# A change to a kernel

A Trainium2 kernel in raw Bass. Each change is traced through the code before it is run; then its result is given, and at the end why.

## The inputs

The reference program's inputs, by name, type and shape:

~~~text
x: float32 [3125, 256]
src: int32 [103125]
dst: int32 [103125]
edge_attr_8: float32 [103125, 8]
edge_weight: float32 [103125]
L0_gnn_Wq: float32 [256, 256]
L0_gnn_Wk: float32 [256, 256]
L0_gnn_Wv: float32 [256, 256]
L0_gnn_Wo: float32 [256, 256]
L0_ffn_router_w1: float32 [256, 128]
L0_ffn_router_b1: float32 [128]
L0_ffn_router_w2: float32 [128, 6]
L0_ffn_router_b2: float32 [6]
L0_ffn_expert_w1: float32 [6, 256, 256]
L0_ffn_expert_b1: float32 [6, 256]
L0_ffn_expert_w2: float32 [6, 256, 256]
L0_ffn_expert_b2: float32 [6, 256]
L0_ffn_expert_w3: float32 [6, 256, 256]
L0_ffn_expert_b3: float32 [6, 256]
L1_gnn_weight: float32 [256, 256]
L1_gnn_attn_l: float32 [4, 64]
L1_gnn_attn_r: float32 [4, 64]
L1_ffn_Wr: float32 [256, 8]
L1_ffn_br: float32 [8]
L1_ffn_W1: float32 [8, 256, 256]
L1_ffn_b1: float32 [8, 256]
L1_ffn_g1: float32 [8, 256]
L1_ffn_be1: float32 [8, 256]
L1_ffn_m1: float32 [8, 256]
L1_ffn_v1: float32 [8, 256]
L1_ffn_W2: float32 [8, 256, 256]
L1_ffn_b2: float32 [8, 256]
L1_ffn_g2: float32 [8, 256]
L1_ffn_be2: float32 [8, 256]
L1_ffn_m2: float32 [8, 256]
L1_ffn_v2: float32 [8, 256]
L1_ffn_Wo: float32 [8, 256, 256]
L1_ffn_bo: float32 [8, 256]
L2_gnn_W: float32 [2, 128, 256]
L2_gnn_b: float32 [2, 128]
L2_gnn_a: float32 [2, 256]
L2_ffn_weight: float32 [256, 256]
L2_ffn_bias: float32 [256]
L3_gnn_W: float32 [256, 256]
L3_gnn_b: float32 [256]
L3_ffn_gamma: float32 [256]
L3_ffn_beta: float32 [256]
L3_ffn_Wr: float32 [256, 8]
L3_ffn_br: float32 [8]
L3_ffn_W1: float32 [8, 256, 512]
L3_ffn_b1: float32 [8, 512]
L3_ffn_W2: float32 [8, 512, 256]
L3_ffn_b2: float32 [8, 256]
~~~

## The kernel

This version passes the check below. Parts that the changes do not touch are left out, as marked.

~~~python
import concourse.bass as bass
from concourse import mybir
from contextlib import ExitStack
fp32 = mybir.dt.float32
i32 = mybir.dt.int32
bf16 = mybir.dt.bfloat16
ALU = mybir.AluOpType
ACT = mybir.ActivationFunctionType
AX = mybir.AxisListType
P = 128
N = 3125
F = 256
E = 103125
TILES = -(-N // P)
NP = TILES * P
GROUP = 5
# ... lines 17 to 22 left out
    def sb(self, name, shape, dt=fp32):
        return self.ctx.enter_context(self.nc.sbuf_tensor(f"{self.name}_{name}", shape, dt))
    def ps(self, name, shape, dt=fp32):
        return self.ctx.enter_context(self.nc.psum_tensor(f"{self.name}_{name}", shape, dt))
    def sem(self, name):
        self.sems.append(self.nc.alloc_semaphore(f"{self.name}_{name}"))
        return self.sems[-1]
# ... lines 30 to 32 left out
def rows(dram, g, n):
    return dram[bass.ds(g * n, n), :].rearrange("(t p) d -> p t d", p=P)
# ... lines 35 to 37 left out
    return bass.IndirectOffsetOnAxis(ap=ap, axis=0)
# ... lines 39 to 41 left out
    row = rows_to.shape[2] if rows_to is not None else sum(o.shape[1] for o in out_drams)
# ... lines 43 to 46 left out
        ident = s.sb("ident", [P, P])
        w = s.sb("w", [P, 2, row])
        bias = s.sb("bias", [P, row]) if bias_dram is not None else None
# ... lines 50 to 59 left out
        prod = s.sb("prod", [P, F]) if dots else None
        og = [s.sb(f"og{v}", [P, GROUP, row]) for v in range(2)] if rows_to is None else None
        tp = s.ps("tp", [P, 3 * 512])
        po = [s.ps(f"po{i}", [P, 1024]) for i in range(2)]
# ... lines 64 to 70 left out
        const_loaded = s.sem("const_loaded")
# ... lines 72 to 81 left out
        tile_out = s.sem("tile_out")
        stored = [s.sem(f"stored{v}") for v in range(2)]
# ... lines 84 to 281 left out
MIX = 4
def moe_phase(nc, name, ident_dram, left, right, x_dram, mixed_dram, out_dram, router, gate, w1, hidden_act, w2, w3, b3,
              beside, inner_norm=None):
    Ex, _, H = w1.shape
    MB = H // P
    deep = w2 is not None
    KC = 2 if deep else MB
    halves = [(0, 3), (3, GROUP)]
# ... lines 290 to 292 left out
        ident = s.sb("ident", [P, P])
# ... lines 294 to 316 left out
        score = s.sb("score", [P, TILES, MIX])
# ... lines 318 to 331 left out
        acc = s.sb("acc", [P, GROUP, F])
        before = s.sb("before", [P, Ex, Ex])
# ... lines 334 to 340 left out
        total = s.sb("total", [P, TILES])
        if gate != "softmax":
            sel = s.sb("sel", [P, TILES, Ex])
            over = s.sb("over", [P, TILES, Ex, Ex])
# ... lines 345 to 349 left out
        const_loaded = s.sem("const_loaded")
# ... lines 351 to 380 left out
        stored = s.sem("stored")
# ... lines 382 to 708 left out
PAIR = 2 * P
REGION = NP + PAIR
SLABS = 3
ROW = F + 4
TARGET_ROW, CHOICE, AHEAD, SHARE = F, F + 1, F + 2, F + 3
def sparse_moe_phase(nc, name, ident_dram, before_dram, x_dram, out_dram, sorted_dram, router, gate, w1, act_1, b1,
                     w2, b2, w3, b3, inner_norm=None, slab=None, clear=None):
    Ex, _, H = w1.shape
    MB = H // P
# ... lines 718 to 720 left out
    BLOCKS = TILES + Ex
# ... lines 722 to 727 left out
    with ExitStack() as ctx:
        s = Scope(nc, ctx, name)
        ident = s.sb("ident", [P, P])
# ... lines 731 to 766 left out
        prior = s.sb("prior", [P, Ex, Ex])
# ... lines 768 to 771 left out
        over_all = s.sb("over", [P, GROUP, Ex, Ex])
# ... lines 773 to 786 left out
        ends = s.sb("ends", [P, Ex])
        shift = s.sb("shift", [P, Ex])
        count = s.sb("count", [P, BLOCKS + 1], i32)
# ... lines 790 to 796 left out
        rows_of = s.sb("rows_of", [P, Ex], i32)
        total = s.sb("total", [P, 1], i32)
# ... lines 799 to 820 left out
        const_loaded = s.sem("const_loaded")
# ... lines 822 to 885 left out
        def blocks_of(eng, run, loaded=None):
# ... lines 887 to 903 left out
        with nc.Block() as block:
# ... lines 905 to 982 left out
                def wait_apart(sem, value):
                    pool.wait_ge(sem, value)
                    pool.sem_inc(pool_waited, 1)
# ... lines 986 to 1004 left out
            def _(act):
# ... lines 1006 to 1011 left out
                for step in range(PARTS + 1):
# ... lines 1013 to 1019 left out
                    if step < PARTS:
# ... lines 1021 to 1026 left out
                        if routed:
                            for i, (t0, t1) in enumerate(halves(step)):
                                act.wait_ge(router_hidden, HALVES[step] + i + 1)
                                act.activation(rh[:, t0 * P:t1 * P], pA[i][:, 0:(t1 - t0) * P], ACT.Relu,
                                               bias=rb1[:, 0:1]).then_inc(router_act, 1)
# ... lines 1032 to 1036 left out
                def run(e, b):
                    for j in range(HID):
                        act.wait_ge(hidden_product, b * HID + (j + 1))
                        if j < MB:
                            to, bias = h1[:, j, :], ha[:, e, j:j + 1]
                        else:
                            to, bias = h2[:, j - MB, :], hb[:, e, j - MB:j - MB + 1]
# ... lines 1044 to 1046 left out
            def _(pe):
# ... lines 1048 to 1124 left out
                def turn():
# ... lines 1126 to 1159 left out
            def _(dve):
                def norm(g):
# ... lines 1162 to 1164 left out
                    for i in range(norms):
                        of = x if i == 0 else xn
# ... lines 1167 to 1188 left out
                def choose(g):
                    mine, n = of_part(g), size(g)
                    wide, pairs = [P, n, Ex], [P, n, Ex, Ex]
                    z, z2, ex, top, both = (v[:, 0:n] for v in (z_all, z2_all, ex_all, top_all, both_all))
                    over, same, numbered = (v[:, 0:n] for v in (over_all, same_all, numbered_all))
# ... lines 1194 to 1403 left out
R = 8
SETS = 4
LAG = 2
SLOTS = 64
MAIN = SLOTS // R
ALL_TILES = TILES + 3
N_EXTRA, EXTRA_BASE = 0, 1
NODE, START, DEGREE, TARGET = 0, 1, 2, 3
EDGE_ROWS = -(-E // P)
BUCKETS = P
HEADS = 8
HD = F // HEADS
MSG = HEADS * (HD + 1)
STATE = MSG + HEADS
EDGE = 1 + HEADS
BIG = 1e30
SCALE = float(HD) ** 0.5
ALL_BODIES = TILES * MAIN + 2 * SETS + SETS
def find_edges(nc, s, perm, edges_dram, edges):
# ... lines 1423 to 1433 left out
    def compute(dve, g):
# ... lines 1435 to 1445 left out
        bias = edges[:].bitcast(fp32)[:, mine, :, 1:EDGE]
# ... lines 1447 to 1450 left out
def front_phase(nc, name, a, ends_dram, keys_dram, order_dram, perm, counts, natural, place, main_bodies, edges, kv_dram,
                q_dram):
    with ExitStack() as ctx:
        s = Scope(nc, ctx, name)
        before = s.sb("before", [P, P])
# ... lines 1456 to 1459 left out
        ends = s.sb("ends", [P, EDGE_ROWS], i32)
# ... lines 1461 to 1465 left out
        row = s.sb("row", [P, TILES], i32)
# ... lines 1467 to 1476 left out
        keys = run[:].bitcast(i32).rearrange("p b k -> p (b k)").rearrange("p (k b) -> p k b", b=P)
        mine = s.sb("mine", [P, BUCKETS])
        total = s.sb("total", [P, BUCKETS])
# ... lines 1480 to 1489 left out
        ident = s.sb("ident", [P, P])
        w = s.sb("w", [P, 2, 3 * F])
        rows_in = [s.sb(f"rows_in{v}", [P, GROUP, F]) for v in range(2)]
        stats = s.sb("stats", [P, GROUP, 6])
        mv = s.sb("mv", [P, GROUP, 2])
        std = s.sb("std", [P, GROUP])
        rstd = s.sb("rstd", [P, GROUP])
# ... lines 1497 to 1503 stand in the diff
        po = [s.ps(f"po{v}", [P, 1024]) for v in range(2)]
        ends_loaded = s.sem("ends_loaded")
        before_loaded = s.sem("before_loaded")
        pool_set = s.sem("pool_set")
# ... lines 1508 to 1519 left out
        const_loaded = s.sem("const_loaded")
# ... lines 1521 to 1527 left out
        tile_out = s.sem("tile_out")
        stored = [s.sem(f"stored{v}") for v in range(2)]
# ... lines 1530 to 1532 left out
        with nc.Block() as block:
            @block.sync
            def _(sp):
                sp.dma_start(ends[:], across(ends_dram, EDGE_ROWS)).then_inc(ends_loaded, 16)
                def load(g):
                    sp.dma_start(rows_in[g % 2][:], rows(a["x"], g, GROUP * P)).then_inc(rows_loaded[g], 16)
                load(0)
                sp.dma_start(ident[:], a["ident"]).then_inc(const_loaded, 16)
                for at, m in enumerate((a["L0_gnn_Wk"], a["L0_gnn_Wv"], a["L0_gnn_Wq"])):
                    sp.dma_start(w[:, :, at * F:(at + 1) * F], m.rearrange("(k p) n -> p k n", p=P)).then_inc(const_loaded, 16)
# ... lines 1543 to 1550 left out
            def _(pool):
                pool.iota(node[:], [[P, ALL_TILES]], base=0, channel_multiplier=1)
                pool.iota(apart[:], [[-1, P]], base=0, channel_multiplier=1, allow_small_or_imprecise_dtypes=True)
                pool.iota(iota_bucket[:], [[1, BUCKETS]], base=0, channel_multiplier=0, allow_small_or_imprecise_dtypes=True)
# ... lines 1555 to 1560 stand in the diff
                pool.drain()
                pool.memset(again[:, :, 0:1], 0.0)
                pool.drain().then_inc(pool_set, 1)
                for k in range(TILES):
                    if k % GROUP == 0:
                        pool.wait_ge(row_ready, k // GROUP + 1)
                    pool.indirect_dma_start(out=keys[:, k, :], out_offset=None, in_=keys_dram,
                                            in_offset=rows_at(row[:, k:k + 1])).then_inc(keys_loaded[k // GROUP], 16)
# ... lines 1569 to 1574 left out
                pool.partition_all_reduce(most[:], degf[:], P, bass.bass_isa.ReduceOp.max).then_inc(most_ready, 1)
# ... lines 1576 to 1578 left out
            def _(act):
                def deviate(g):
                    act.wait_ge(var_ready, g + 1)
                    act.activation(std[:], mv[:, :, 1], ACT.Sqrt, bias=epsb[:, 0:1]).then_inc(std_ready, 1)
                def copy_turned(g):
# ... lines 1584 to 1586 left out
                    act.activation(xT[g % 2][:].rearrange("p t k n -> p (t k n)"), tp[:, 0:2 * GROUP * P],
                                   ACT.Copy).then_inc(xT_ready, 1)
                def take(g, t):
                    at = g * GROUP + t
# ... lines 1591 to 1597 stand in the diff
                deviate(1)
                for g in range(GROUPS):
                    take(g, 0)
                    take(g, 1)
# ... lines 1602 to 1606 left out
                        deviate(2)
                    if g == 2:
                        deviate(4)
# ... lines 1610 to 1617 stand in the diff
            def _(pe):
                def turn(g):
                    pe.wait_ge(xn_ready, g + 1)
                    if g >= 1:
                        pe.wait_ge(xT_ready, g)
                    for t in range(GROUP):
                        for k in range(2):
                            c = (t * 2 + k) * P
                            last = nc.tensor.transpose(tp[:, c:c + P], xn[g % 2][:, t, k * P:(k + 1) * P], ident[:])
                    last.then_inc(turned, 1)
                def product(g, t):
                    at = g * GROUP + t
                    if at >= 2:
                        pe.wait_ge(tile_out, at - 1)
# ... lines 1632 to 1647 left out
                pe.wait_ge(const_loaded, 64)
# ... lines 1649 to 1663 left out
            def _(dve):
# ... lines 1665 to 1672 left out
                def scale(g):
# ... lines 1674 to 1743 left out
                for g in range(GROUPS):
                    of = run[:, :, tiles_of(g)]
# ... lines 1746 to 1775 left out
                dve.tensor_scalar(main_bodies[:], bodies[:, 0:TILES], float(MAIN), None, ALU.min)
                dve.tensor_scalar(table[:, :, N_EXTRA], bodies[0:1, :], float(MAIN), 0.0, ALU.subtract, ALU.max)
# ... lines 1778 to 1787 left out
                scale(4)
                for g in range(GROUPS):
                    mark_unused(dve, g)
# ... lines 1791 to 1809 stand in the diff
        past = all_got[:].rearrange("p s r f -> p (s r f)")[:, 0:ALL_BODIES * TILES]\
# ... lines 1811 to 1867 stand in the diff
                def wait_apart(sem, value):
                    pool.wait_ge(sem, value)
                    pool.sem_inc(pool_waited, 1)
                wait_apart(plan_ready, 1)
# ... lines 1872 to 1942 stand in the diff
                    dve.tensor_scalar(groups[:], groups[:], SETS.bit_length() - 1, None, ALU.logical_shift_right)
                    dve.tensor_reduce(tile[:], past[:], AX.X, ALU.add)
                    dve.drain()
                    dve.tensor_tensor(past[:], past[:], over(main_bodies[:], every, "p (a t) -> p a t", a=1), ALU.mult)
                    dve.drain()
                    dve.tensor_reduce(turn[:], past[:], AX.X, ALU.add)
# ... lines 1949 to 2013 stand in the diff
        edge = s.sb("edge", [P, 1], i32)
# ... lines 2015 to 2022 stand in the diff
        record_ready = s.sem("record_ready")
        own_loaded = s.sem("own_loaded")
        state_loaded = s.sem("state_loaded")
# ... lines 2026 to 2031 left out
        stored = s.sem("stored")
        pool_waited = s.sem("pool_waited")
        def slots(eng, body):
            total = eng.value_load(counts[0:1, (ALL_TILES - 1) * 2 + EXTRA_BASE:(ALL_TILES - 1) * 2 + EXTRA_BASE + 1],
                                   min_val=0, max_val=E)
            with eng.If(total > 0):
                with eng.Fori(0, TILES) as t:
# ... lines 2039 to 2042 left out
        with nc.Block() as block:
            @block.gpsimd
            def _(pool):
                def tile(t, n, base):
                    pool.wait_ge(record_ready, t + 1)
                    pool.sem_inc(pool_waited, 1)
                    pool.indirect_dma_start(out=own[:], out_offset=None, in_=q_dram,
                                            in_offset=rows_at(record[:, NODE:NODE + 1])).then_inc(own_loaded, 16)
                    pool.dma_start(state[:], state_dram[bass.ds(t * P, P), :]).then_inc(state_loaded, 16)
                    with pool.Fori(0, n * R) as i:
                        at = base * R + i + 1
                        pool.wait_ge(edge_ready, at)
                        pool.sem_inc(pool_waited, 1)
# ... lines 2056 to 2058 left out
                        pool.sem_inc(pool_waited, 1)
# ... lines 2060 to 2062 left out
                    pool.sem_inc(pool_waited, 1)
                    pool.dma_start(state_dram[bass.ds(t * P, P), :], state[:]).then_inc(stored, 16)
                    pool.wait_ge(stored, t * 16 + 16)
                slots(pool, tile)
            @block.scalar
            def _(act):
                def tile(t, n, base):
                    with act.Fori(0, n * R) as i:
                        at = base * R + i + 1
                        act.wait_ge(shifted, at)
                        act.activation(weight[:].rearrange("p a h -> p (a h)"), score[:].rearrange("p a h -> p (a h)"),
                                       ACT.Exp).then_inc(weight_ready, 1)
                slots(act, tile)
            @block.vector
            def _(dve):
                sums = state[:, 0:MSG].rearrange("p (h d) -> p h d", h=HEADS)
                peak = state[:, MSG:STATE]
                def over(ap, n):
                    return ap.rearrange("p (h a) -> p h a", a=1).to_broadcast([P, HEADS, n])
                def tile(t, n, base):
                    dve.tensor_copy(record[:].rearrange("p (a c) -> p a c", a=1), perm[:, bass.ds(t, 1), :])
# ... lines 2084 to 2090 left out
                    dve.tensor_scalar(edgef[:], edgef[:], float(SLOTS), None, ALU.add)
                    dve.drain()
                    with dve.Fori(0, n * R) as i:
                        at = base * R + i + 1
                        dve.tensor_scalar(edge[:], edgef[:], float(E), None, ALU.min)
                        dve.drain().then_inc(edge_ready, 1)
                        dve.tensor_tensor(taken[:], edgef[:], endf[:], ALU.is_lt)
                        dve.drain()
# ... lines 2099 to 2107 stand in the diff
                        dve.tensor_scalar(score[:, 0, :], score[:, 0, :], taken[:, 0:1], pen[:, 0:1], ALU.mult, ALU.add)
                        dve.drain()
                        dve.tensor_tensor(top[:], score[:, 0, :], peak, ALU.max)
                        dve.drain()
                        dve.tensor_tensor(score[:, 0, :], score[:, 0, :], top[:], ALU.subtract)
                        dve.tensor_tensor(score[:, 1, :], peak, top[:], ALU.subtract)
                        dve.drain().then_inc(shifted, 1)
                        dve.tensor_copy(peak, top[:])
# ... lines 2116 to 2127 stand in the diff
def own_rows(nc, s, loaded, state_dram, place, natural):
    raw = s.sb("raw", [P, TILES, STATE])
    degree = s.sb("degree", [P, TILES])
    inv = s.sb("inv", [P, GROUP, HEADS])
    def gather(pool):
        for k in range(TILES):
            pool.indirect_dma_start(out=raw[:, k, :], out_offset=None, in_=state_dram[0:NP, :],
                                    in_offset=rows_at(place[:, k:k + 1])).then_inc(loaded[k // GROUP], 16)
    def normalize(dve, g, to, ready):
# ... lines 2137 to 2139 left out
        sums = raw[:, g * GROUP:(g + 1) * GROUP, 0:MSG].rearrange("p t (h d) -> p t h d", h=HEADS)
        dve.reciprocal(inv[:], sums[:, :, :, HD])
# ... lines 2142 to 2151 left out
DENSE = 22
LATE = TILES - DENSE
# ... lines 2154 to 2157 left out
def find_slots(nc, s, natural, links_dram, slots, cell_at, cell_of):
    low, high, weight = slots[:, 0], slots[:, 1], slots[:, 2]
# ... lines 2160 to 2164 left out
    late = slice(DENSE, TILES)
# ... lines 2166 to 2170 left out
    source = s.sb("source", [P, LATE, SLOTS])
# ... lines 2172 to 2209 left out
    def find_cells(dve):
        wide = [P, LATE, SLOTS]
# ... lines 2212 to 2239 left out
def add_cells(s, tables, cell_at, cell_of, rounds):
    added = [[s.sem(f"cells_added{j}_{t}") for t in range(LATE)] for j in range(2)]
    pool_waited = s.sem("cells_waited")
    def run(pool):
        issued = [0, 0]
        for i, j in rounds:
            for t in range(LATE):
                if issued[j] > 0:
                    pool.wait_ge(added[j][t], issued[j] * 16)
                    pool.sem_inc(pool_waited, 1)
# ... lines 2250 to 2253 left out
        for j in range(2):
            for t in range(LATE):
                if issued[j] > 0:
                    pool.wait_ge(added[j][t], issued[j] * 16)
                    pool.sem_inc(pool_waited, 1)
    return run
def table_phase(nc, name, a, slots, count_rows, weight_slabs, xt_dram, left, right_rows, beside):
# ... lines 2261 to 2263 left out
    BOTH = 2 * TILES
    HALF = CHUNK // 2
    AHEAD = 4
    TURNS = -(-BOTH // CHUNK)
    with ExitStack() as ctx:
        s = Scope(nc, ctx, name)
        ident = s.sb("ident", [P, P])
# ... lines 2271 to 2289 left out
        const_loaded = s.sem("const_loaded")
# ... lines 2291 to 2309 left out
        with nc.Block() as block:
            @block.sync
            def _(sp):
                sp.dma_start(ident[:], a["ident"]).then_inc(const_loaded, 16)
# ... lines 2314 to 2342 left out
            def _(dve):
# ... lines 2344 to 2355 left out
                def build(i, v):
# ... lines 2357 to 2362 left out
                    for c in range(CHUNKS):
                        at = slice(c * CHUNK, (c + 1) * CHUNK)
                        to = spread[c % AHEAD]
# ... lines 2366 to 2404 left out
            def _(act):
                def read(i, v):
                    act.wait_ge(slab_stored, i * 16 + 16)
                    for c in range(CHUNKS):
                        act.wait_ge(pairs_summed, i * CHUNKS + (c + (AHEAD + 1)))
                        at = slice(c * CHUNK, (c + 1) * CHUNK)
                        of = p_pair[c % 2][:, :, 0:HALF * 2 * BOTH].rearrange("p b (r n) -> p n b r", r=HALF)
# ... lines 2412 to 2422 left out
def spill_phase(nc, name, perm, counts, src_dram, weight_dram, count_table, weight_table):
    with ExitStack() as ctx:
# ... lines 2425 to 2434 left out
        source = s.sb("source", [P, 1], i32)
        weight = s.sb("weight", [P, 1])
# ... lines 2437 to 2448 left out
        def slots(eng, body):
            total = eng.value_load(counts[0:1, (ALL_TILES - 1) * 2 + EXTRA_BASE:(ALL_TILES - 1) * 2 + EXTRA_BASE + 1],
                                   min_val=0, max_val=E)
# ... lines 2452 to 2522 left out
def edge_phase(nc, name, h, number, cells_of, x_dram, out_dram):
    HEADS = 2
    HD = F // HEADS
    C = HD + 1
    PER = 512 // C
    PASSES = 3
    BLOCKS = -(-TILES // PASSES)
    BANKS = -(-BLOCKS * HEADS // PER)
    passes = [(b, min(b + BLOCKS, TILES)) for b in range(0, TILES, BLOCKS)]
    with ExitStack() as ctx:
# ... lines 2533 to 2540 left out
        fade = s.sb("fade", [P, TILES, HEADS])
# ... lines 2542 to 2560 left out
        out_ready = s.sem("out_ready")
        stored = s.sem("stored")
        def rows_of(dram, b0, b1):
            return dram[b0 * P:b1 * P, :].rearrange("(k p) n -> p k n", p=P)
        with nc.Block() as block:
            @block.sync
            def _(sp):
                for n, (b0, b1) in enumerate(passes):
                    if n > 0:
                        sp.wait_ge(out_ready, n)
                        sp.dma_start(rows_of(out_dram, *passes[n - 1]), x[:, 0:passes[n - 1][1] - passes[n - 1][0], :])\
                            .then_inc(stored, 16)
                        sp.wait_ge(stored, 16 * n)
                    sp.dma_start(x[:, 0:b1 - b0, :], rows_of(x_dram, b0, b1)).then_inc(x_loaded, 16)
                sp.wait_ge(out_ready, PASSES)
                sp.dma_start(rows_of(out_dram, *passes[-1]), x[:, 0:passes[-1][1] - passes[-1][0], :]).then_inc(stored, 16)
                sp.wait_ge(stored, 16 * PASSES)
            @block.gpsimd
            def _(pool):
                pool.memset(zero[:], 0.0)
                pool.drain().then_inc(zero_set, 1)
                for k in range(GROUP):
                    pool.sem_inc(cell_used[k], 1)
                pool.sem_inc(exps_used, 2)
                pool.sem_inc(edge_used, 2)
            @block.scalar
            def _(act):
                act.activation(fade[:], h[:, :, F + HEADS:F + 2 * HEADS], ACT.Exp, scale=-0.2).then_inc(fade_ready, 1)
                act.wait_ge(rows_ready, 1)
                for n, (b0, b1) in enumerate(passes):
                    w = (b1 - b0) * P
                    with act.Fori(0, GROUPS) as g:
                        for k in range(GROUP):
# ... lines 2594 to 2596 left out
                            for v in range(HEADS):
                                act.wait_ge(exps_used, (g * GROUP + (n * TILES + k)) * HEADS + (v + 1))
                                act.activation(steep[v][:, 0:w], number[:, v, b0 * P:b1 * P], ACT.Exp, scale=-0.8,
                                               bias=minus[:, bass.ds(g * GROUP + k, 1), v]).then_inc(exps_ready, 1)
                    act.wait_ge(low_ready, n + 1)
                    act.activation(low[:, 0:(b1 - b0) * F], low[:, 0:(b1 - b0) * F], ACT.Exp).then_inc(low_exp, 1)
            @block.tensor
            def _(pe):
                pe.wait_ge(zero_set, 1)
                pe.wait_ge(rows_ready, 1)
                for n, (b0, b1) in enumerate(passes):
# ... lines 2608 to 2612 left out
                    with pe.Fori(0, GROUPS) as g:
                        for k in range(GROUP):
                            for v in range(HEADS):
                                pe.wait_ge(edge_ready, (g * GROUP + (n * TILES + k)) * HEADS + (v + 1))
                                of = edge[v]
                                for b in range(b1 - b0):
                                    unit = b * HEADS + v
                                    to = unit // PER * 512 + unit % PER * C
# ... lines 2621 to 2629 left out
            def _(dve):
# ... lines 2631 to 2653 left out
                for n, (b0, b1) in enumerate(passes):
# ... lines 2655 to 2682 left out
                    for u0, u1, of in parts(0, HD):
                        dve.tensor_tensor(value[:, u0:u1, :], of,
                                          inv[:, u0:u1].rearrange("p (u a) -> p u a", a=1).to_broadcast([P, u1 - u0, HD]),
                                          ALU.mult)
                    dve.drain().then_inc(sums_read, 1)
                    dve.tensor_scalar(low[:, 0:units * HD], vf, 0.0, None, ALU.min).then_inc(low_ready, 1)
# ... lines 2689 to 2691 left out
                    dve.scalar_tensor_tensor(xf, low[:, 0:units * HD], -1.0, xf, ALU.add, ALU.add)
                    dve.drain().then_inc(out_ready, 1)
def build_program(nc, a, out):
    def dram(name, shape, dt=fp32):
# ... lines 2696 to 2702 stand in the diff
    by_expert = dram("by_expert", (8 * REGION, ROW))
    count_table = dram("count_table", (TABLE_TILES * P * NP, 1))
    weight_table = dram("weight_table", (TABLE_TILES * P * NP, 1))
    count_rows = count_table.rearrange("(r c) a -> r (c a)", c=NP)
    weight_slabs = weight_table.rearrange("(t p n) a -> t p (n a)", p=P, n=NP)
    with nc.sbuf_tensor("perm", [P, ALL_TILES, 4], i32) as perm, \
            nc.sbuf_tensor("counts", [1, ALL_TILES * 2], i32) as counts, \
# ... lines 2710 to 2712 left out
        with nc.sbuf_tensor("edges", [P, TILES, SLOTS, EDGE], i32) as edges:
            front_phase(nc, "front", a, a["dst_ends"], a["dst_key"], order, perm, counts, natural, place, main_bodies, edges,
                        kv, q)
            attention_phase(nc, "gnn0", a, perm, main_bodies, edges, kv, q, state)
        overflow_phase(nc, "over", perm, counts, a["edges"], kv, q, state)
# ... lines 2718 to 2721 left out
        with nc.sbuf_tensor("cell_at", [P, 2, LATE, SLOTS], i32) as cell_at, \
# ... lines 2723 to 2725 left out
            with nc.sbuf_tensor("left", [P, TILES, F + 8], fp32) as left, \
                    nc.sbuf_tensor("right", [P, TILES, F + 8], fp32) as right:
                with nc.sbuf_tensor("slots", [P, 3, SLOT_TILES, SLOTS], fp32) as slots:
# ... lines 2729 to 2789 left out
~~~

## The check

Each version is built for the chip and then run in the instruction-level simulator with its race detector on. The run must end, and the outputs must be finite and agree with the reference within bounds. A version can fail by a data race, a semaphore race, a deadlock, NaN or inf, wrong values, a read of memory that it has not written, or a refusal by the build. The simulator fills memory that was never written with NaN and refuses most reads of bytes that still belong to an earlier tile.

## Change 1, to the kernel above

~~~diff
--- before.py
+++ after.py
@@ -1497,7 +1497,7 @@
         epsb = s.sb("epsb", [P, 1])
         xn = [s.sb(f"xn{v}", [P, GROUP, F]) for v in range(2)]
         xT = [s.sb(f"xT{v}", [P, GROUP, 2, P]) for v in range(2)]
-        og = [s.sb(f"og{v}", [P, GROUP, 3 * F]) for v in range(2)]
+        og = [s.sb(f"og{v}", [P, GROUP, 3 * MSG]) for v in range(2)]
         p_order = s.ps("p_order", [P, 512])
         p_next, p_count = p_order[:, 0:P], p_order[:, P:3 * P]
         tp = s.ps("tp", [P, 3 * 512])
@@ -1555,6 +1555,8 @@
                 pool.memset(epsb[:], EPS)
                 pool.memset(ones[:], 1.0)
                 pool.memset(onesf[:], 1.0)
+                for v in range(2):
+                    pool.memset(og[v][:].rearrange("p t (h d) -> p (t h) d", d=HD + 1)[:, :, HD], 1.0)
                 pool.memset(spare[:], 0)
                 pool.memset(start[:, TILES:TILES + 1], float(E))
                 pool.memset(again[:], 1.0)
@@ -1591,7 +1593,9 @@
                     act.wait_ge(product_ready, at + 1)
                     if t == 0 and g >= 2:
                         act.wait_ge(stored[g % 2], 32 * (g // 2))
-                    act.activation(og[g % 2][:, t, :], po[at % 2][:, 0:3 * F], ACT.Copy).then_inc(tile_out, 1)
+                    to = og[g % 2][:, t, :].rearrange("p (h d) -> p h d", d=HD + 1)
+                    act.activation(to[:, :, 0:HD], po[at % 2][:, 0:3 * F].rearrange("p (h d) -> p h d", d=HD),
+                                   ACT.Copy).then_inc(tile_out, 1)
                 act.wait_ge(pool_set, 1)
                 deviate(0)
                 copy_turned(0)
@@ -1610,8 +1614,8 @@
                     for t in range(2, GROUP):
                         take(g, t)
                     act.wait_ge(tile_out, GROUP * g + GROUP)
-                    act.dma_start(rows(kv_dram, g, GROUP * P), og[g % 2][:, :, 0:2 * F]).then_inc(stored[g % 2], 16)
-                    act.dma_start(rows(q_dram, g, GROUP * P), og[g % 2][:, :, 2 * F:3 * F]).then_inc(stored[g % 2], 16)
+                    act.dma_start(rows(kv_dram, g, GROUP * P), og[g % 2][:, :, 0:2 * MSG]).then_inc(stored[g % 2], 16)
+                    act.dma_start(rows(q_dram, g, GROUP * P), og[g % 2][:, :, 2 * MSG:3 * MSG]).then_inc(stored[g % 2], 16)
                 for v in range(2):
                     act.wait_ge(stored[v], 32 * len(range(v, GROUPS, 2)))
             @block.tensor
@@ -1791,19 +1795,16 @@
 def attention_phase(nc, name, a, perm, main_bodies, edges, kv_dram, q_dram, state_dram):
     with ExitStack() as ctx:
         s = Scope(nc, ctx, name)
-        q = s.sb("q", [P, TILES, F])
-        all_got = s.sb("got", [P, SETS, R, 2 * F])
+        q = s.sb("q", [P, TILES, MSG])
+        all_got = s.sb("got", [P, SETS, R, 2 * MSG])
         got = [all_got[:, k] for k in range(SETS)]
         index = [s.sb(f"index{k}", [P, R], i32) for k in range(SETS)]
-        prod = [s.sb(f"prod{v}", [P, R, HEADS, HD + 1]) for v in range(2)]
-        msg = [s.sb(f"msg{k}", [P, R, HEADS, HD]) for k in range(SETS)]
-        weight = [s.sb(f"weight{k}", [P, R, HEADS]) for k in range(SETS)]
-        weight_sum = s.sb("weight_sum", [P, HEADS])
+        prod = s.sb("prod", [P, R, HEADS, HD])
         score = [s.sb(f"score{v}", [P, R + 1, HEADS]) for v in range(2)]
         keep = [s.sb(f"keep{k}", [P, HEADS]) for k in range(SETS)]
-        out = [s.sb(f"out{k}", [P, STATE]) for k in range(SETS)]
-        peak = [out[k][:, MSG:STATE] for k in range(SETS)]
+        acc = s.sb("acc", [P, TILES + 1, STATE])
         ident = s.sb("ident", [P, P])
+        scaled = s.sb("scaled", [P, P])
         number = s.sb("number", [P, ALL_BODIES])
         ones = s.sb("ones", [P, TILES])
         ends = s.sb("ends", [P, TILES])
@@ -1811,57 +1812,51 @@
             .rearrange("p (b t) -> p b t", t=TILES)
         tile = s.sb("tile", [P, ALL_BODIES])
         turn = s.sb("turn", [P, ALL_BODIES])
-        first = s.sb("first", [P, ALL_BODIES])
-        tile_of = s.sb("tile_of", [P, ALL_BODIES], i32)
+        tile_of = s.sb("tile_of", [P, LAG + ALL_BODIES], i32)
         piece_of = s.sb("piece_of", [P, ALL_BODIES], i32)
+        done_at = s.sb("done_at", [P, TILES], i32)
         groups = s.sb("groups", [P, 1], i32)
         p_msg = [s.ps(f"p_msg{k}", [P, 512]) for k in range(SETS)]
-        p_both = [s.ps(f"p_both{v}", [P, 512]) for v in range(2)]
-        p_q = [p_both[v][:, 0:F] for v in range(2)]
-        p_weight = [p_both[v][:, F:F + R * HEADS] for v in range(2)]
+        p_q = [s.ps(f"p_q{v}", [P, 512]) for v in range(2)]
+        p_weight = [s.ps(f"p_weight{v}", [P, 512]) for v in range(2)]
         const_loaded = s.sem("const_loaded")
+        scaled_ready = s.sem("scaled_ready")
         number_set = s.sem("number_set")
         plan_ready = s.sem("plan_ready")
         q_loaded = s.sem("q_loaded")
         index_ready = s.sem("index_ready")
         gathered = [s.sem(f"gathered{k}") for k in range(SETS)]
-        released = [s.sem(f"released{k}") for k in range(SETS)]
+        summed = [s.sem(f"summed{k}") for k in range(SETS)]
         pool_waited = s.sem("pool_waited")
         staged = s.sem("staged")
         shifted = s.sem("shifted")
         weights_ready = s.sem("weights_ready")
         keep_ready = s.sem("keep_ready")
-        summed = s.sem("summed")
+        msg_ready = s.sem("msg_ready")
         out_ready = s.sem("out_ready")
         stored = s.sem("stored")
-        all_stored = s.sem("all_stored")
         bias = edges[:].bitcast(fp32).rearrange("p t s c -> p (t s) c")
         source = edges[:].rearrange("p t s c -> p (t s) c")
         def group_count(eng):
             return eng.value_load(groups[0:1, 0:1], min_val=1, max_val=TILES * MAIN // SETS)
+        def piece(eng, b):
+            return eng.value_load(piece_of[0:1, bass.ds(b, 1)], min_val=0, max_val=TILES * MAIN - 1)
         with nc.Block() as block:
             @block.sync
             def _(sp):
                 sp.dma_start(ident[:], a["ident"]).then_inc(const_loaded, 16)
                 sp.wait_ge(plan_ready, 1)
-                with sp.Fori(0, group_count(sp)) as g:
-                    for k in range(SETS):
-                        b = g * SETS + k
-                        t = sp.value_load(tile_of[0:1, bass.ds(b, 1)], min_val=0, max_val=TILES)
-                        sp.wait_ge(out_ready, b + (LAG + 1))
-                        sp.wait_ge(stored, 16 * b + 16 * SETS)
-                        sp.dma_start(state_dram[bass.ds(t * P, P), :], out[k][:]).then_inc(stored, 16)
-                sp.wait_ge(stored, group_count(sp) * (16 * SETS) + 16 * SETS)
-                sp.sem_inc(all_stored, 1)
+                for t in range(TILES):
+                    finished = sp.value_load(done_at[0:1, t:t + 1], min_val=1, max_val=TILES * MAIN + LAG)
+                    sp.wait_ge(out_ready, finished)
+                    sp.dma_start(state_dram[t * P:(t + 1) * P, :], acc[:, t, :]).then_inc(stored, 16)
+                sp.wait_ge(stored, 16 * TILES)
             @block.gpsimd
             def _(pool):
                 pool.iota(number[:], [[1, ALL_BODIES]], base=0, channel_multiplier=0, allow_small_or_imprecise_dtypes=True)
                 pool.drain().then_inc(number_set, 1)
                 for k in range(SETS):
-                    pool.sem_inc(released[k], 1)
-                pool.sem_inc(stored, 16 * SETS)
-                pool.sem_inc(summed, LAG)
-                pool.sem_inc(keep_ready, 1)
+                    pool.sem_inc(summed[k], 1)
                 for k in range(TILES):
                     pool.indirect_dma_start(out=q[:, k, :], out_offset=None, in_=q_dram,
                                             in_offset=rows_at(perm[:, k, NODE:NODE + 1])).then_inc(q_loaded, 16)
@@ -1872,71 +1867,59 @@
                 with pool.Fori(0, group_count(pool)) as g:
                     for k in range(SETS):
                         wait_apart(index_ready, g * SETS + (k + 1))
-                        wait_apart(released[k], g + 1)
+                        wait_apart(summed[k], g + 1)
                         for r in range(R):
                             pool.indirect_dma_start(out=got[k][:, r, :], out_offset=None, in_=kv_dram,
                                                     in_offset=rows_at(index[k][:, r:r + 1])).then_inc(gathered[k], 16)
             @block.scalar
             def _(act):
-                def piece(b):
-                    return act.value_load(piece_of[0:1, bass.ds(b, 1)], min_val=0, max_val=TILES * MAIN - 1)
-                def find_index(b, k):
-                    at = piece(b)
-                    act.activation(index[k][:], source[:, bass.ds(at * R, R), 0], ACT.Copy).then_inc(index_ready, 1)
-                def stage(b, v):
-                    at = piece(b)
-                    act.activation(p_q[v].rearrange("p (a n) -> p a n", a=1), q[:, bass.ds(at // MAIN, 1), :],
-                                   ACT.Copy, scale=SCALE)
-                    act.activation(prod[v][:, :, :, HD], bias[:, bass.ds(at * R, R), 1:EDGE], ACT.Copy).then_inc(staged, 1)
                 act.wait_ge(plan_ready, 1)
-                for k in range(SETS):
-                    find_index(k, k)
-                act.wait_ge(q_loaded, 16 * TILES)
-                stage(0, 0)
                 with act.Fori(0, group_count(act)) as g:
                     for k in range(SETS):
                         b, v = g * SETS + k, k % 2
                         act.wait_ge(shifted, b + 1)
-                        act.activation(p_weight[v], score[v][:, 0:R, :].rearrange("p r h -> p (r h)"),
+                        act.activation(p_weight[v][:, 0:R * HEADS], score[v][:, 0:R, :].rearrange("p r h -> p (r h)"),
                                        ACT.Exp).then_inc(weights_ready, 1)
-                        act.activation(score[1 - v][:, R, :], peak[k], ACT.Identity, bias=first[:, bass.ds(b + 1, 1)])
-                        act.activation(keep[k][:], score[v][:, R, :], ACT.Exp)
-                        act.activation(weight[k][:], score[v][:, 0:R, :], ACT.Exp).then_inc(keep_ready, 1)
-                        stage(b + 1, 1 - v)
-                        find_index(b + SETS, k)
+                        act.activation(keep[k][:], score[v][:, R, :], ACT.Exp).then_inc(keep_ready, 1)
             @block.tensor
             def _(pe):
+                def stage(b, v):
+                    rows_of = q[:, bass.ds(piece(pe, b) // MAIN, 1), :].rearrange("p a (h d) -> p (a h) d", h=HEADS)
+                    nc.tensor.matmul(p_q[v][:, 0:F], scaled[:], rows_of[:, :, 0:HD], start=True, stop=True).then_inc(staged, 1)
                 pe.wait_ge(const_loaded, 16)
+                pe.wait_ge(scaled_ready, 1)
                 pe.wait_ge(plan_ready, 1)
+                pe.wait_ge(q_loaded, 16 * TILES)
+                for v in range(2):
+                    stage(v, v)
                 with pe.Fori(0, group_count(pe)) as g:
                     for k in range(SETS):
-                        b = g * SETS + k
-                        pe.wait_ge(released[k], g + 2)
-                        pe.wait_ge(keep_ready, b + 2)
-                        for r in range(0, R, 2):
-                            last = nc.tensor.matmul(p_msg[k][:], ident[:],
-                                                    msg[k][:, r:r + 2].rearrange("p r h d -> p (r h d)"),
-                                                    start=(r == 0), stop=(r == R - 2))
-                        last.then_inc(summed, 1)
+                        b, v = g * SETS + k, k % 2
+                        pe.wait_ge(msg_ready, b + 1)
+                        stage(b + 2, v)
+                        for r in range(R):
+                            last = nc.tensor.matmul(p_msg[k][:, 0:MSG], ident[:], got[k][:, r, MSG:2 * MSG],
+                                                    start=(r == 0), stop=(r == R - 1))
+                        last.then_inc(summed[k], 1)
             @block.vector
             def _(dve):
                 def over(ap, shape, pattern, **kw):
                     return ap.rearrange(pattern, **kw).to_broadcast(shape)
+                def find_index(b, k):
+                    dve.tensor_copy(index[k][:], source[:, bass.ds(piece(dve, b) * R, R), 0]).then_inc(index_ready, 1)
                 def plan():
                     every = [P, ALL_BODIES, TILES]
                     dve.memset(ones[:], 1.0)
-                    dve.memset(score[0][:, R, :], -BIG)
-                    for k in range(SETS):
-                        dve.memset(out[k][:], 0.0)
-                        dve.memset(keep[k][:], 0.0)
+                    dve.memset(tile_of[:, 0:LAG], TILES)
                     for k in range(SETS - LAG, SETS):
                         dve.memset(p_msg[k][:], 0.0)
-                        dve.memset(weight[k][:], 0.0)
+                        dve.memset(keep[k][:], 0.0)
                     dve.drain()
                     dve.tensor_tensor_scan(ends[:], ones[:], main_bodies[:], 0.0, ALU.mult, ALU.add)
                     dve.drain()
                     dve.wait_ge(number_set, 1)
                     dve.tensor_scalar(groups[:], ends[:, TILES - 1:TILES], float(SETS - 1), None, ALU.add)
+                    dve.tensor_scalar(done_at[:], ends[:], float(LAG), None, ALU.add)
                     dve.tensor_tensor(past[:], over(number[:], every, "p (b a) -> p b a", a=1),
                                       over(ends[:], every, "p (a t) -> p a t", a=1), ALU.is_ge)
                     dve.drain()
@@ -1949,65 +1932,76 @@
                     dve.drain()
                     dve.tensor_tensor(turn[:], number[:], turn[:], ALU.subtract)
                     dve.drain()
-                    dve.tensor_scalar(first[:], turn[:], 0.0, -BIG, ALU.is_equal, ALU.mult)
                     dve.scalar_tensor_tensor(turn[:], tile[:], float(MAIN), turn[:], ALU.mult, ALU.add)
                     dve.drain()
                     dve.tensor_scalar(piece_of[:], turn[:], float(TILES * MAIN - 1), None, ALU.min)
-                    dve.tensor_copy(tile_of[:], tile[:])
+                    dve.tensor_copy(tile_of[:, LAG:], tile[:])
                     dve.drain().then_inc(plan_ready, 1)
-                def by_head(ap):
-                    return ap[:, 0:MSG].rearrange("p (h d) -> p h d", h=HEADS)
-                def keep_part(k):
-                    dve.tensor_reduce(weight_sum[:], weight[k % SETS][:].rearrange("p r h -> p h r"), AX.X, ALU.add)
-                    dve.tensor_tensor(by_head(out[k % SETS]), by_head(out[(k - 1) % SETS]),
+                def sums_of(t):
+                    return acc[:, bass.ds(t, 1), 0:MSG].rearrange("p a (h d) -> p (a h) d", h=HEADS)
+                def peak_of(t):
+                    return acc[:, bass.ds(t, 1), MSG:STATE].rearrange("p a h -> p (a h)")
+                def tile_at(b):
+                    return dve.value_load(tile_of[0:1, bass.ds(b, 1)], min_val=0, max_val=TILES)
+                def fade(t, k):
+                    dve.tensor_tensor(sums_of(t), sums_of(t),
                                       over(keep[k % SETS][:], [P, HEADS, HD + 1], "p (h a) -> p h a", a=1), ALU.mult)
-                def add_sums(k, count):
-                    of = by_head(out[k % SETS])
-                    halves = p_msg[k % SETS][:].rearrange("p (r h d) -> p r h d", r=2, h=HEADS)
-                    dve.drain()
-                    dve.tensor_tensor(of[:, :, HD], of[:, :, HD], weight_sum[:], ALU.add)
-                    dve.wait_ge(summed, count)
-                    for i in range(2):
-                        dve.tensor_tensor(of[:, :, 0:HD], of[:, :, 0:HD], halves[:, i], ALU.add)
-                        last = dve.drain()
-                    last.then_inc(out_ready, 1)
+                def add_sums(t, k, times):
+                    dve.wait_ge(summed[k % SETS], times)
+                    dve.tensor_tensor(sums_of(t), sums_of(t),
+                                      p_msg[k % SETS][:, 0:MSG].rearrange("p (h d) -> p h d", h=HEADS), ALU.add)\
+                        .then_inc(out_ready, 1)
                 plan()
+                for k in range(SETS):
+                    find_index(k, k)
+                dve.wait_ge(const_loaded, 16)
+                dve.tensor_scalar(scaled[:], ident[:], SCALE, None, ALU.mult).then_inc(scaled_ready, 1)
+                dve.memset(acc[:, :, 0:MSG], 0.0)
+                dve.memset(acc[:, :, MSG:STATE], -BIG)
+                dve.drain()
                 with dve.Fori(0, group_count(dve)) as g:
                     for k in range(SETS):
                         b, v = g * SETS + k, k % 2
-                        keys = got[k][:, :, 0:F].rearrange("p r (h d) -> p r h d", h=HEADS)
-                        values = got[k][:, :, F:2 * F].rearrange("p r (h d) -> p r h d", h=HEADS)
-                        wide = [P, R, HEADS, HD]
+                        keys = got[k][:, :, 0:MSG].rearrange("p r (h d) -> p r h d", h=HEADS)[:, :, :, 0:HD]
+                        values = got[k][:, :, MSG:2 * MSG].rearrange("p r (h d) -> p r h d", h=HEADS)
                         dve.wait_ge(gathered[k], g * (16 * R) + 16 * R)
                         dve.wait_ge(staged, b + 1)
-                        dve.tensor_tensor(prod[v][:, :, :, 0:HD], keys,
-                                          over(p_q[v], wide, "p (a h d) -> p a h d", a=1, h=HEADS), ALU.mult)
+                        dve.tensor_tensor(prod[:], keys, over(p_q[v][:, 0:F], [P, R, HEADS, HD], "p (a h d) -> p a h d", a=1, h=HEADS),
+                                          ALU.mult)
+                        t, late = tile_at(b + LAG), tile_at(b)
+                        at = piece(dve, b)
+                        dve.tensor_copy(score[v][:, R, :], peak_of(t))
+                        find_index(b + SETS, k)
                         dve.drain()
                         dve.tensor_reduce(score[v][:, 0:R, :].rearrange("p r h -> p (r h)"),
-                                          prod[v][:].rearrange("p r h d -> p (r h) d"), AX.X, ALU.add)
-                        dve.drain()
-                        dve.wait_ge(keep_ready, b + 1)
-                        dve.wait_ge(stored, 16 * b + 16)
-                        dve.tensor_reduce(peak[k], score[v][:].rearrange("p r h -> p h r"), AX.X, ALU.max)
-                        dve.drain()
-                        dve.tensor_tensor(score[v][:], score[v][:], over(peak[k], [P, R + 1, HEADS], "p (a h) -> p a h", a=1),
+                                          prod[:].rearrange("p r h d -> p (r h) d"), AX.X, ALU.add)
+                        dve.drain()
+                        dve.tensor_tensor(score[v][:, 0:R, :], score[v][:, 0:R, :], bias[:, bass.ds(at * R, R), 1:EDGE], ALU.add)
+                        dve.drain()
+                        dve.tensor_reduce(peak_of(t), score[v][:].rearrange("p r h -> p h r"), AX.X, ALU.max)
+                        dve.drain()
+                        dve.tensor_tensor(score[v][:], score[v][:], over(peak_of(t), [P, R + 1, HEADS], "p (a h) -> p a h", a=1),
                                           ALU.subtract).then_inc(shifted, 1)
-                        keep_part(k - LAG)
+                        fade(late, k - LAG)
+                        dve.drain()
                         dve.wait_ge(weights_ready, b + 1)
-                        dve.tensor_tensor(msg[k][:], values,
-                                          over(p_weight[v], wide, "p (r h a) -> p r h a", h=HEADS, a=1),
-                                          ALU.mult).then_inc(released[k], 1)
-                        add_sums(k - LAG, b + 1)
+                        dve.tensor_tensor(values, values,
+                                          over(p_weight[v][:, 0:R * HEADS], [P, R, HEADS, HD + 1], "p (r h a) -> p r h a",
+                                               h=HEADS, a=1), ALU.mult).then_inc(msg_ready, 1)
+                        add_sums(late, k - LAG, g + (2 if k >= LAG else 1))
                 total = group_count(dve) * SETS
-                for late in range(LAG):
-                    dve.wait_ge(keep_ready, total + 1)
-                    keep_part(late - LAG)
-                    add_sums(late - LAG, total + (late + 1))
+                for end in range(LAG):
+                    late = tile_at(total + end)
+                    dve.drain()
+                    dve.wait_ge(keep_ready, total)
+                    fade(late, end - LAG)
+                    dve.drain()
+                    add_sums(late, end - LAG, group_count(dve) + 1)
 def overflow_phase(nc, name, perm, counts, edges_dram, kv_dram, q_dram, state_dram):
     with ExitStack() as ctx:
         s = Scope(nc, ctx, name)
         record = s.sb("record", [P, 4], i32)
-        own = s.sb("own", [P, F])
+        own = s.sb("own", [P, MSG])
         state = s.sb("state", [P, STATE])
         edgef = s.sb("edgef", [P, 1])
         endf = s.sb("endf", [P, 1])
@@ -2015,8 +2009,8 @@
         taken = s.sb("taken", [P, 1])
         pen = s.sb("pen", [P, 1])
         one_edge = s.sb("one_edge", [P, EDGE], i32)
-        row = s.sb("row", [P, 2 * F])
-        prod = s.sb("prod", [P, F])
+        row = s.sb("row", [P, 2 * MSG])
+        prod = s.sb("prod", [P, MSG])
         score = s.sb("score", [P, 2, HEADS])
         top = s.sb("top", [P, HEADS])
         weight = s.sb("weight", [P, 2, HEADS])
@@ -2099,9 +2093,10 @@
                         dve.tensor_scalar(pen[:], taken[:], 1.0, BIG, ALU.subtract, ALU.mult)
                         dve.tensor_scalar(edgef[:], edgef[:], 1.0, None, ALU.add)
                         dve.wait_ge(row_loaded, at * 16)
-                        dve.scalar_tensor_tensor(prod[:], row[:, 0:F], SCALE, own[:], ALU.mult, ALU.mult)
-                        dve.drain()
-                        dve.tensor_reduce(score[:, 0, :], prod[:].rearrange("p (h d) -> p h d", h=HEADS), AX.X, ALU.add)
+                        dve.scalar_tensor_tensor(prod[:], row[:, 0:MSG], SCALE, own[:], ALU.mult, ALU.mult)
+                        dve.drain()
+                        dve.tensor_reduce(score[:, 0, :], prod[:].rearrange("p (h d) -> p h d", h=HEADS)[:, :, 0:HD], AX.X,
+                                          ALU.add)
                         dve.drain()
                         dve.tensor_tensor(score[:, 0, :], score[:, 0, :], one_edge[:].bitcast(fp32)[:, 1:EDGE], ALU.add)
                         dve.drain()
@@ -2116,12 +2111,10 @@
                         dve.wait_ge(weight_ready, at)
                         dve.tensor_tensor(sums, sums, over(weight[:, 1, :], HD + 1), ALU.mult)
                         dve.tensor_tensor(prod[:].rearrange("p (h d) -> p h d", h=HEADS),
-                                          row[:, F:2 * F].rearrange("p (h d) -> p h d", h=HEADS), over(weight[:, 0, :], HD),
-                                          ALU.mult)
-                        dve.drain()
-                        dve.tensor_tensor(sums[:, :, 0:HD], sums[:, :, 0:HD], prod[:].rearrange("p (h d) -> p h d", h=HEADS),
-                                          ALU.add)
-                        dve.tensor_tensor(sums[:, :, HD], sums[:, :, HD], weight[:, 0, :], ALU.add)
+                                          row[:, MSG:2 * MSG].rearrange("p (h d) -> p h d", h=HEADS),
+                                          over(weight[:, 0, :], HD + 1), ALU.mult)
+                        dve.drain()
+                        dve.tensor_tensor(sums, sums, prod[:].rearrange("p (h d) -> p h d", h=HEADS), ALU.add)
                         dve.drain()
                     dve.drain().then_inc(tile_done, 1)
                 slots(dve, tile)
@@ -2696,7 +2689,7 @@
         return nc.dram_tensor(name, shape, dt, kind="Internal").ap()
     ident = a["ident"]
     order = dram("order", (NP, 4), i32)
-    kv, q = dram("kv", (NP, 2 * F)), dram("q", (NP, F))
+    kv, q = dram("kv", (NP, 2 * MSG)), dram("q", (NP, MSG))
     state = dram("state", ((TILES + 1) * P, STATE))
     xs = [a["x"]] + [dram(f"x{i}", (NP, F)) for i in range(1, 6)]
     xt = dram("xt", (NP, F + 8))
~~~

### Trace

1. Hunks in order.
 - Front `og` widens to 3*MSG = 792 columns.
 - Pool writes ones at column HD of every 33.
 - `take` writes a strided destination.
 - The stores use MSG widths.
 - Attention: `q`, `got` widen. `msg`, `weight`, `weight_sum`, `out`, `first` go. `acc`, `scaled`, `done_at` come. `tile_of` gains LAG entries. `p_q` and `p_weight` become four tensors.
 - Semaphores: `released`, `all_stored` go, `summed[k]`, `msg_ready`, `scaled_ready` come. Staging moves to the tensor engine and `find_index` to the vector engine.
 - SP stores from `acc`; the overflow phase and DRAM `kv`, `q` use MSG rows.

2. Front ones. 792/33 = 24 heads in each of 5 tiles, so the memset covers [P,120] elements. It stands before `pool.drain()` and `drain().then_inc(pool_set, 1)`. The scalar engine starts with `act.wait_ge(pool_set, 1)` and only writes `to[:, :, 0:HD]`, so the ones survive every reuse of `og`. Source 0:768 splits into [24,32], equal to the destination. Keys, values and queries take columns 0:264, 264:528, 528:792, matching both DMAs and the DRAM shapes. `og` grows by 2*5*24*4 = 960 bytes.

3. Space in attention. MSG = 264, STATE = 272. New main buffers: q 26400, got 67584, prod 8192, acc 28288, scaled 512, together 130976 bytes. The old q, got, prod, msg, weight and out came to 25600+65536+16896+32768+1024+4352 = 146176. It shrinks. PSUM: 4 `p_msg` + 2 `p_q` + 2 `p_weight` = 8 banks of 2 KiB, exactly all. `past` needs 212*25 = 5300 floats of 16896.

4. Plan indices. At most 50 groups, 200 bodies. `stage(b + 2)` reaches 201, `find_index(b + SETS)` 203, below 212. `tile_of` has 214 entries; entry b+LAG is the tile of body b, entry b that of body b-2. The first two hold 25, the spare row of `acc`. Padding bodies also get 25. `piece_of` is clamped at 199. `plan` ends in a drain before the register loads.

5. Can `summed[k]` be met by the wrong increment? Pool adds 1 to each. At g=0,k=0 the vector engine waits `summed[2]` >= 1; the tensor engine cannot add there before `msg_ready` 3, later in vector order. g=0,k=2 waits `summed[0]` >= 2, pool's one plus body 0. g=1,k=0 waits `summed[2]` >= 2, body 2. At the end, groups+1 for k=2,3. Each count has one history.

6. `got[k]` is now multiplied in place. Pool refills it after `wait_apart(summed[k], g + 1)`: at g=1 the value 2 means body k's matmuls finished, which followed `msg_ready`, which followed the reads of the keys. The first fill waits `plan_ready`, after the last drained use of `past`.

7. `index[k]` is overwritten by `find_index(b + SETS, k)` after `gathered[k]` reached 128*(g+1), so all eight gathers that read it have landed. Pool needs `index_ready` b+1, supplied four bodies earlier. No cycle appears.

8. PSUM. `stage(0)` and `stage(1)` precede the loop. `stage(b + 2, v)` follows `msg_ready` b+1, after the read of `p_q[v]` for body b. `p_weight[v]` is rewritten after `shifted` b+1, later than the multiply of body b-2. `p_msg[k]` of body b is read in body b+2 and rewritten at b+4 behind `msg_ready` b+5. `p_msg[2]`, `[3]` are zeroed whole for the first two late adds. Each matmul group starts with `start` at r=0 and owns its bank. The vector instructions have one PSUM tensor each.

9. The loop wait on `keep_ready` is gone. Does `fade(late, k-LAG)` see `keep` of body b-2? In body b-1 the vector engine waited `weights_ready` >= b. That increment belongs to the scalar instruction queued after the keep instruction of body b-2. The Trainium skill (ScalarE/VectorE queues) calls these queues strict FIFO, and its semaphore rule makes an attached increment a completion signal. The same chain protects `score[v][:, R, :]` from its next `tensor_copy`. The tail waits `keep_ready` total. `keep[2]`, `[3]` are first zeroed.

10. Vector hazards. Copy of the old peak, reduce of scores, bias add, max and subtract each have a drain between dependent steps. `prod` single-buffered: its reduce is drained before the next write. `fade`, drain, multiply, `add_sums`; the next `fade` comes after several drains. In the tail a drain precedes each `fade`. `scaled` is written after `const_loaded` and carries its increment.

11. Arithmetic. A tile begins with sums 0 and peak -BIG, so its first keep is 0 against a real peak, or multiplies zeros. The value rows' ones column summed with the weights gives the denominator, replacing `weight_sum`. The query is scaled once through `scaled`, and the reduce takes only 0:HD.

12. Stores. Tile t ends with body ends[t]-1, finished in iteration ends[t]+1, where `out_ready` is ends[t]+2 = `done_at`. With the tail total+2 is reached, at least 202 at the maximum. Later bodies touch other rows. All 25 tiles are stored, and SP waits 16*25.

13. Overflow. `own`, `row` and `prod` match the DRAM widths; the gather lines into `row` are left out. The extra product of ones is dropped by `[:, :, 0:HD]`; the add over HD+1 columns includes weight*1 and follows a drain.

14. Builder questions. `"p a (h d) -> p (a h) d"` on `acc` merges a of size 1 with stride 272 against 264; a unit dimension names no second element, but the builder's handling is not printed. SP makes 25 register loads, and the vector body many; register limits are not printed either. The matmul pairs a [8,32] moving view with 256 output columns, equal in count.

15. Forecast. No ordering, count or index fault is found. The riskiest new access is `keep` in `fade` without its own wait, closed by `dve.wait_ge(weights_ready, b + 1)` of the previous body. The remaining doubt is a refusal over the views or registers. A pass is expected.

Verdict before the run: it passes the check (chance of passing: 77 in 100).

### Result

The version passed the check. It also gave the right result on a Trainium2 chip.

## Why change 1 passed

A near version failed with a data race:

~~~text
RaceCondition: Single-core race (core 0)
READ(gnn0_acc) without proper synchronization with prior op WRITE(gnn0_acc) which is DVE instruction #1388, but this READ is only synchronized with DVE instructions through #1386.
Prior Instruction I-2277 : DVE TensorTensor wait:S[gnn0_summed1]>=R[DVE_tmp_2177] out=[dt.float32@gnn0_acc_set:R[DVE_tmp_2271][[7072, 128], [1, 264]]] in=[dt.float32@gnn0_acc_set:R[DVE_tmp_2271][[7072, 128], [1, 264]], dt.float32@gnn0_p_msg1_set:[[512, 128], [1, 264]]] op=AluOpType.add  update:S[gnn0_out_ready]++1
[cut]
~~~

From that version to this one:

~~~diff
--- before.py
+++ after.py
@@ -1993,4 +1993,5 @@
                 for end in range(LAG):
                     late = tile_at(total + end)
+                    dve.drain()
                     dve.wait_ge(keep_ready, total)
                     fade(late, end - LAG)
~~~

The easiest place to break is the hand-over from the loop to the tail. All running sums now live in `acc`, updated in place by `fade` and `add_sums` through a register-held row. In the loop each `fade` comes after several drains. The last body's `add_sums(late, k - LAG, ...)` ends with no drain. The tail's first `fade` then reads `sums_of(t)`. `dve.wait_ge(keep_ready, total)` covers the scalar engine's work and the vector work up to the last `shifted` increment, not the add that follows it. The `dve.drain()` before it orders the two.

The near version lacked exactly that line. Its message names the prior write: `gnn0_acc`, adding `p_msg1` after a wait on `summed1`. Index 1 is `k - LAG` at k=3, the loop's last body. The read was synchronized only through #1386, and the write is #1388. The reading instruction is cut from the message; likely it is the tail's first `fade`. The second tail pass has the same pair after the `p_msg2` add, and the same line covers it.

The rule, from the message and the repair: a vector read of bytes an earlier vector instruction wrote needs a drain or wait between them. The Trainium skill (VectorE) likewise says the automatic flush does not make a same-engine read-after-write safe, and its PSUM page says an explicit drain waits until the engine is idle.

The trace in hindsight. The forecast was right. Step 10 decided it: "In the tail a drain precedes each `fade`" is the line the near version lacked. Recounted and agreeing: 130976 and 146176 bytes, 960 bytes, 5300 floats of 16896, 212 bodies, 214 entries, `out_ready` 202. Step 15 ranked `keep` in `fade` as the riskiest access, though the message reports a read of `acc`, likely the tail's. Step 13 noted that the gather into `row` is left out, and step 14 left the view with a unit dimension and the register count open; the pass settles both of step 14's doubts for this build.

To carry over. When sums move into one in-place accumulator updated in a software-pipelined loop, check the last write of the loop against the first read of the tail for a drain, because a wait on another engine's semaphore does not order two vector instructions unless that engine raised it after a wait that covers the first of them.
